# A change to a kernel

A Trainium2 kernel in raw Bass. Each change is traced through the code before it is run; then its result is given, and at the end why.

## The inputs

The reference program's inputs, by name, type and shape:

~~~text
x: float32 [2500, 256]
src: int32 [42500]
dst: int32 [42500]
edge_attr_256: float32 [42500, 256]
edge_attr_64: float32 [42500, 64]
edge_type_8: int32 [42500]
L0_gnn_W1: float32 [8, 256, 256]
L0_gnn_self_w1: float32 [256, 256]
L0_gnn_b1: float32 [256]
L0_gnn_W2: float32 [8, 256, 256]
L0_gnn_self_w2: float32 [256, 256]
L0_gnn_b2: float32 [256]
L1_gnn_W_edge: float32 [64, 64]
L1_gnn_W_n2m: float32 [128, 256]
L1_gnn_Wq: float32 [128, 128]
L1_gnn_bq: float32 [128]
L1_gnn_Wk: float32 [128, 128]
L1_gnn_bk: float32 [128]
L1_gnn_Wv: float32 [128, 128]
L1_gnn_bv: float32 [128]
L1_gnn_We: float32 [128, 64]
L1_gnn_Wskip: float32 [128, 128]
L1_gnn_bskip: float32 [128]
L1_gnn_Wbeta: float32 [1, 384]
L1_gnn_W_m2n: float32 [256, 128]
L2_gnn_W_l1: float32 [256, 256]
L2_gnn_b1: float32 [256]
L2_gnn_W_r1: float32 [256, 256]
L2_gnn_W_l2: float32 [256, 256]
L2_gnn_b2: float32 [256]
L2_gnn_W_r2: float32 [256, 256]
L3_gnn_W1: float32 [256, 256]
L3_gnn_b1: float32 [256]
L3_gnn_W2: float32 [256, 256]
L3_gnn_b2: float32 [256]
~~~

## The kernel

This version passes the check below. Parts that the changes do not touch are left out, as marked.

~~~python
import concourse.bass as bass
from concourse import mybir
from contextlib import ExitStack
F32 = mybir.dt.float32
BF16 = mybir.dt.bfloat16
I32 = mybir.dt.int32
ALU = mybir.AluOpType
ACT = mybir.ActivationFunctionType
AX = mybir.AxisListType
P = 128
N = 2500
E = 42500
D = 256
REL = 8
DM = 128
DR = 64
HEADS = 4
HC = DM // HEADS
NB = -(-N // P)
LAST = N - (NB - 1) * P
NPAD = NB * P
TILES = -(-E // P)
EP = TILES * P
COLS = TILES
CH = 3
TQ = TILES // CH
SLOTS = TILES + NB - 1
# ... lines 28 to 37 stand in the diff
WC = D + 1
SM_SCALE = float(HC) ** -0.5
BIASES = ["l0_b1", "l0_b2", "l1_qs", "l1_kv", "l2_b1", "l2_b2", "l3_b1", "l3_b2"]
EPS = 1e-5
SLOPE = 0.015
class At:
    def __init__(self, i, step, k):
        self.i, self.step, self.k = i, step, k
# ... lines 46 to 48 left out
    def of(self, ring):
        return self.k % ring
    @property
    def turn(self):
        return self.k // self.step if self.i is None else self.i + self.k // self.step
    def in_ring(self, ring):
        return self.k // ring if self.i is None else self.i * (self.step // ring) + self.k // ring
    def plus(self, d):
        return At(self.i, self.step, self.k + d)
def dyn(at):
    return bass.ds(at.n, 1)
def pipeline(eng, count, step, stages, beside=()):
    first, last = max(lead for lead, _ in stages), min(lead for lead, _ in stages)
# ... lines 62 to 65 left out
    for tick in range(-first, -last):
        for lead, body in stages:
# ... lines 68 to 76 left out
    for tick in range(turns * step - last, count - last):
        for lead, body in stages:
            if 0 <= tick + lead < count:
                body(At(None, step, tick + lead))
class Chain:
    def __init__(self, eng, sem):
        self.eng, self.sem, self.count, self.loop = eng, sem, 0, None
# ... lines 84 to 89 left out
    def step(self, ins):
        ins.then_inc(self.sem, 1)
        self.count += 1
    def link(self, ins):
        self.step(ins)
        self.after()
# ... lines 96 to 102 left out
def build(nc, a, out):
    top = ExitStack()
    def sb(name, shape, dt=F32, ctx=top):
        return ctx.enter_context(nc.sbuf_tensor(name, shape, dt))
    def sem(name):
        return top.enter_context(nc.semaphore(name))
    def dram(name, shape):
        return nc.dram_tensor(name, shape, F32, kind="Internal").ap()
    x = sb("x", [P, NB, D])
    h = sb("h", [P, NB, D])
    s = sb("s", [P, NB, D])
# ... lines 114 to 121 stand in the diff
    ones = sb("ones", [P, P])
    iota_s = sb("iota_s", [P, SLOTS])
    iota_t = sb("iota_t", [P, CH])
# ... lines 125 to 131 stand in the diff
    identb = sb("identb", [P, P], BF16)
    iota = sb("iota", [P, P])
    biases = sb("biases", [P, len(BIASES), D])
    small = sb("small", [P, 4, NB])
    ps = top.enter_context(nc.psum_tensor("ps", [P, 8, 512], F32))
    records = nc.dram_tensor("records", (EP, 4), I32, kind="Internal").ap()
    edge_sorted = dram("edge_sorted", (EP, DR + D))
    table0 = dram("table0", (NPAD * REL, D))
    table1 = dram("table1", (NPAD * REL, D))
    kv_table = dram("kv_table", (NPAD, 2 * DM))
    h_table = dram("h_table", (NPAD, D))
    h1_table = dram("h1_table", (NPAD, D))
# ... lines 144 to 153 stand in the diff
        with ExitStack() as ctx:
            first_next = sb("first_next", [P, 4], I32, ctx)
            block_of = sb("block_of", [P, COLS + 1], I32, ctx)
            block_f = sb("block_f", [P, COLS + 1], F32, ctx)
            breaks = sb("breaks", [P, COLS], F32, ctx)
            count = sb("count", [P, 1], F32, ctx)
            loaded, filled, iotas, x_cleared, x_loaded = (
                sem(f"in_{n}") for n in ("loaded", "filled", "iotas", "x_cleared", "x_loaded"))
            counted, total = sem("breaks_counted"), sem("breaks_total")
            with nc.Block() as block:
                @block.sync
                def _(sp):
                    sp.dma_start(rec_p[:, :, :].rearrange("p t c -> p (t c)"),
                                 a["records"][0:EP, :].rearrange("(p t) c -> p (t c)", p=P)).then_inc(loaded, 16)
                    sp.dma_start(first_next[:, :], a["records"][COLS:EP + 1:COLS, :]).then_inc(loaded, 16)
                    sp.wait_ge(x_cleared, 1)
                    sp.dma_start(x[:, 0:NB - 1, :], a["x"][0:(NB - 1) * P, :].rearrange("(b p) f -> p b f", p=P)).then_inc(x_loaded, 16)
                    sp.dma_start(x[0:LAST, NB - 1, :], a["x"][(NB - 1) * P:N, :]).then_inc(x_loaded, 16)
                    sp.dma_start(biases[:, :, :].rearrange("p k c -> p (k c)"), a["biases"].to_broadcast([P, len(BIASES) * D])).then_inc(x_loaded, 16)
                    load_weights(sp, w_rel, a["l0_w1"])
                    sp.wait_ge(x_loaded, 48)
                @block.gpsimd
                def _(pool):
                    pool.memset(x[:, NB - 1, :], 0.0).then_inc(x_cleared, 1)
                    pool.memset(ones[:, :], 1.0).then_inc(filled, 1)
                    pool.memset(ident[:, :], 1.0).then_inc(filled, 1)
                    pool.wait_ge(filled, 2)
                    pool.affine_select(out=ident[:, :], in_=ident[:, :], pattern=[[1, P]], compare_op=ALU.is_equal,
                                       fill=0.0, base=0, channel_multiplier=-1).then_inc(filled, 1)
                    pool.iota(iota[:, :], [[1, P]], 0, 0, allow_small_or_imprecise_dtypes=True).then_inc(iotas, 1)
                    pool.iota(iota_s[:, :], [[1, SLOTS]], 0, 0, allow_small_or_imprecise_dtypes=True).then_inc(iotas, 1)
                    pool.iota(iota_t[:, :], [[TQ, CH]], 0, 1, allow_small_or_imprecise_dtypes=True).then_inc(iotas, 1)
                @block.tensor
                def _(pe):
                    pe.wait_ge(filled, 3)
                    pe.wait_ge(counted, 1)
                    pe.matmul(ps[:, 0, 0:1], ones[:, :], count[:, :], start=True, stop=True).then_inc(total, 1)
                @block.vector
                def _(v):
# ... lines 193 to 199 stand in the diff
                    c.link(v.tensor_copy(block_f[:, :], block_of[:, :]))
                    c.link(v.tensor_tensor(breaks[:, :], block_f[:, 0:COLS], block_f[:, 1:], ALU.is_gt))
                    v.tensor_reduce(count[:, :], breaks[:, :], AX.X, ALU.add).then_inc(counted, 1)
                    v.wait_ge(total, 1)
                    c.step(v.tensor_scalar(unsorted[:, :], ps[0:1, 0, 0:1], 1.0, None, ALU.min))
    def sort_edges():
        RB = next(k for k in (3, 2, 1) if COLS % k == 0)
        BUCKETS = NB + 1
        with ExitStack() as ctx:
            block_of = sb("block_of2", [P, COLS], I32, ctx)
            block_f = sb("block_f2", [P, COLS], F32, ctx)
            hit, run, tmp, place, every = (sb(n, [P, COLS], F32, ctx) for n in ("hit", "run", "tmp", "place", "every"))
# ... lines 212 to 214 left out
            base = sb("base", [P, BUCKETS], F32, ctx)
            attr = sb("attr", [P, RB, DR + D], F32, ctx)
            rec = sb("rec", [P, RB, 4], I32, ctx)
            copied, tri_ready, totals_ready, prefix_ready, places_ready, rec_staged, tick = (
                sem(f"sort_{n}") for n in ("copied", "tri", "totals", "prefix", "places", "staged", "tick"))
# ... lines 220 to 225 left out
            with nc.Block() as block:
                @block.sync
                def _(sp):
# ... lines 229 to 233 left out
                    with sp.If(flag > 0):
                        columns = a["edge_attrs"].rearrange("(p t) f -> p t f", p=P)
# ... lines 236 to 275 left out
                def _(pe):
                    flag = is_unsorted(pe)
                    with pe.If(flag > 0):
                        pe.wait_ge(tri_ready, 1)
                        pe.wait_ge(totals_ready, 1)
                        pe.matmul(ps[:, 0, 0:BUCKETS], tri[:, :], tot[:, :], start=True, stop=True).then_inc(prefix_ready, 1)
                        pe.matmul(ps[:, 1, 0:BUCKETS], ones[:, :], tot[:, :], start=True, stop=True).then_inc(prefix_ready, 1)
                @block.vector
                def _(v):
                    flag = is_unsorted(v)
                    with v.If(flag > 0):
# ... lines 287 to 310 left out
                        v.tensor_copy(tmp[:, 0:1], place[:, 0:1]).then_inc(places_ready, 1)
    def make_slots():
        with ExitStack() as ctx:
            rt = sb("rt", [TQ, CH, P, 4], I32, ctx)
            first = sb("first", [TQ, CH], I32, ctx)
            start = sb("start", [TQ, CH], F32, ctx)
            fields = sb("fields", [TQ, 3, CH, P], F32, ctx)
            typ = sb("typ", [TQ, CH, P], F32, ctx)
            begun = sb("begun", [TQ, CH, SLOTS], F32, ctx)
# ... lines 320 to 327 stand in the diff
                    sp.dma_start(rt[:, :, :, :].rearrange("q c p f -> q c (p f)"),
                                 records.rearrange("(c q p) f -> q c (p f)", c=CH, q=TQ)).then_inc(loaded, 16)
                @block.tensor
                def _(pe):
                    pe.wait_ge(begun_ready, 1)
# ... lines 333 to 340 stand in the diff
                @block.vector
                def _(v):
                    c = chain
                    v.wait_ge(loaded, 16)
                    c.link(v.tensor_scalar(first[:, :], rt[:, :, 0, 0], LOG_P, None, ALU.logical_shift_right))
                    c.link(v.tensor_copy(start[:, :], first[:, :]))
                    c.link(v.tensor_scalar(start[:, :], start[:, :], float(NB - 1), None, ALU.min))
                    c.link(v.tensor_tensor(start[:, :], start[:, :], iota_t[0:TQ, :], ALU.add))
                    c.link(v.memset(start[0:1, 0:1], 1e9))
                    for k in range(CH):
                        ins = v.tensor_scalar(begun[:, k, :], iota_s[0:TQ, :], start[:, k:k + 1], None, ALU.is_ge)
                        c.step(ins) if k < CH - 1 else ins.then_inc(begun_ready, 1)
# ... lines 353 to 361 stand in the diff
                        ins = v.tensor_scalar(pick[:, k, :], tile[0:TQ, :], iota_t[0:TQ, k:k + 1], None, ALU.is_equal)
                        c.step(ins) if k < CH - 1 else ins.then_inc(pick_ready, 1)
# ... lines 364 to 375 stand in the diff
    stats = sb("stats", [P, NB, 6])
    x_measured, measured_tiles = sem("x_measured"), [0]
    normed, norm_tiles = sem("normed"), [0]
    def normalised(act, dest, b):
        return act.activation(dest, x[:, b, :].rearrange("p o c -> p (o c)"), ACT.Relu, bias=small[:, 3, b], scale=small[:, 2, b])
    def layernorm(name, write=True, measured=False, meanwhile=None, outputs=None):
        with ExitStack() as ctx:
# ... lines 383 to 385 left out
            with nc.Block() as block:
# ... lines 387 to 405 left out
                def _(act):
                    act.wait_ge(var_ready, nth)
                    act.activation(small[:, 1, :], small[:, 0, :], ACT.Sqrt).then_inc(std_ready, 1)
                    if write:
                        act.wait_ge(scale_ready, nth)
                        for b in range(NB):
                            act.activation(h[:, b, :], x[:, b, :], ACT.Relu, bias=small[:, 3, b:b + 1],
                                           scale=small[:, 2, b:b + 1]).then_inc(normed, 1)
                        norm_tiles[0] += NB
                if outputs is not None:
# ... lines 416 to 438 stand in the diff
    def onehot_maker(v, base):
# ... lines 440 to 465 stand in the diff
            act.wait_ge(added, base + t.plus(BANKS + 1).n)
            act.wait_ge(collected, base + t.plus(4).n)
            act.copy(into[:, block, 0:width], now[:, t.of(4):t.of(4) + 1, 0:width]).then_inc(collected, 1)
        return collect
    def clear_sums(v, base, into, width, cleared, count=2):
        if base == 0:
            v.sem_inc(added, BANKS)
            v.sem_inc(collected, 4)
        v.memset(now[:, 3, 0:width], 0.0).then_inc(cleared, 1)
        v.memset(into[:, :, 0:width], 0.0).then_inc(cleared, 1)
        v.wait_ge(cleared, count)
    tin_ready, turned_in, tin_turned = sem("tin_ready"), sem("tin_turned"), sem("turned_copied")
    multiplied = [sem(f"multiplied{k}") for k in range(5)]
# ... lines 479 to 485 left out
    def node_products(ctx, products):
        if not products:
            return (lambda sp: None), (), ()
        each, tiles, base = len(products), calls["tile"], calls[0]
# ... lines 490 to 495 left out
        work = {"pe": [], "dve": []}
# ... lines 497 to 499 left out
        def add_product(q, first, take, write):
            def before(i):
# ... lines 502 to 506 left out
            def turn_in(i):
                nc.tensor.wait_ge(tin_ready, before(i) + (tiles + 1))
                nc.tensor.wait_ge(tin_turned, before(i) + (tiles + 2))
                for k in range(2):
                    ins = nc.tensor.transpose(ps[:, turned_bank, k * P:(k + 1) * P], tin[:, k * P:(k + 1) * P], ident[:, :])
                ins.then_inc(turned_in, 1)
            def copy_turned(i):
                nc.vector.wait_ge(turned_in, before(i) + (tiles + 3))
                nc.vector.tensor_copy(tt[:, :], ps[:, turned_bank, 0:D]).then_inc(tin_turned, 1)
            def multiply(i):
                nc.tensor.wait_ge(weights_loaded, calls["weights"])
                nc.tensor.wait_ge(tin_turned, before(i) + (tiles + 3))
                nc.tensor.wait_ge(taken[0], before(i) + (base + 1))
                for k in range(2):
                    ins = nc.tensor.matmul(ps[:, product_bank, 0:D], tt[:, k * P:(k + 1) * P], weights[q][:, k, :],
                                           start=k == 0, stop=k == 1)
                ins.then_inc(multiplied[0], 1)
            def use_product(i):
                nc.vector.wait_ge(multiplied[0], before(i) + (base + 1))
# ... lines 526 to 531 stand in the diff
    gather_cleared, clearings = sem("gather_cleared"), [0]
    edge_in, tiles_loaded = [sem(f"edge_in{j}") for j in range(ERING)], [0]
    def load_tiles(sp, columns, buffer, used, base):
        flag = sp.value_load(unsorted[0:1, 0:1], min_val=0, max_val=1)
        def load_from(source):
            def load(t, wait):
                row = sp.value_load(tile_rows[0:1, dyn(t)])
                if wait and t.k % GRP == 0:
                    sp.wait_ge(used, base + t.plus(GRP - ERING).n)
                sp.dma_start(buffer[:, t.of(ERING), :], source[bass.ds(row, P), columns]).then_inc(edge_in[t.of(ERING)], 16)
            for j in range(ERING):
                load(At(None, ERING, j), False)
            with sp.Fori(1, SLOTS // ERING) as i:
                for j in range(ERING):
                    load(At(i, ERING, j), True)
        with sp.If(flag < 1):
# ... lines 548 to 566 stand in the diff
                    load(sp)
# ... lines 568 to 595 stand in the diff
            we_t = sb("we_t", [DR, DM], F32, ctx)
            w_e = sb("w_e", [DR, DM], F32, ctx)
            radial = sb("radial", [P, ERING, P], F32, ctx)
# ... lines 599 to 607 stand in the diff
                    sp.dma_start(w_edge[:, :], a["w_edge"]).then_inc(loaded, 16)
                    sp.dma_start(we_t[:, :], a["we_t"]).then_inc(loaded, 16)
                    load_weights(sp, w_rel, a["l0_w2"])
# ... lines 611 to 668 stand in the diff
                                      "mnew", "md", "r", "me", "ad", "p", "msg", "scaled"))
        e_got = [sem(f"att_e{g}") for g in range(GROUPS)]
        with ExitStack() as ctx:
            e_in = sb("e_in", [P, GROUPS, GRP, DM], F32, ctx)
            onehot_t = sb("onehot_t", [P, 8, P], F32, ctx)
            penalty = sb("penalty", [P, 8, P], BF16, ctx)
            kve = sb("kve", [P, 8, 2, DM], F32, ctx)
            prod = sb("prod", [P, 2, DM], F32, ctx)
# ... lines 677 to 686 left out
            with nc.Block() as block:
                @block.sync
                def _(sp):
                    for g in range(GROUPS):
                        sp.dma_start(e_in[:, g, :, :].rearrange("p s c -> p (s c)"), e_store[g * P:(g + 1) * P, :]).then_inc(e_got[g], 16)
                    with sp.Fori(1, SLOTS // RING) as i:
                        for g in range(GROUPS):
                            sp.wait_ge(kve_ready, (i - 1) * RING + (g + 1) * GRP)
                            sp.dma_start(e_in[:, g, :, :].rearrange("p s c -> p (s c)"),
# ... lines 696 to 706 stand in the diff
                                                bass.IndirectOffsetOnAxis(ap=cur[:, j:j + 1], axis=0)).then_inc(got[j], 16)
                    def add_edge_part(t):
                        pool.wait_ge(got[t.of(RING)], (t.turn + turn) * 16 + 16)
                        pool.wait_ge(e_got[t.of(RING) // GRP], t.turn * 16 + 16)
                        pool.wait_ge(msg_ready, t.plus(1).n)
                        e = e_in[:, t.of(RING) // GRP, t.of(GRP):t.of(GRP) + 1, :].to_broadcast([P, 2, DM])
                        pool.tensor_tensor(kve[:, t.of(8), :, :], ring[:, t.of(RING), 0:2 * DM].rearrange("p (a c) -> p a c", a=2),
                                           e, ALU.add).then_inc(kve_ready, 1)
                    def rescale(t):
                        pool.wait_ge(r_ready, t.plus(1).n)
                        pool.wait_ge(added, base + t.plus(BANKS).n)
                        pool.wait_ge(collected, base + t.plus(1).n)
# ... lines 719 to 723 left out
                def _(pe):
# ... lines 725 to 734 left out
                    def spread_scores(t):
# ... lines 736 to 741 left out
                        for head in range(HEADS):
                            ins = pe.matmul(bank[:, head * P:(head + 1) * P],
# ... lines 744 to 752 left out
                    def turn_onehot(t):
                        pe.wait_ge(hot, base + t.plus(1).n)
                        pe.wait_ge(pen_ready, t.plus(1).n)
                        pe.transpose(ps[:, 0, 0:P], onehot[:, t.of(RING), :], ident[:, :]).then_inc(turned, 1)
# ... lines 757 to 759 left out
                def _(act):
                    act.sem_inc(pen_ready, 1)
# ... lines 762 to 765 left out
                        act.wait_ge(ad_ready, t.plus(2).n)
                        act.activation(msg[:, t.of(4), :, HC], ad[:, t.of(4), :], ACT.Exp, scale=SM_SCALE).then_inc(p_ready, 1)
                    def copy_turned(t):
# ... lines 769 to 775 stand in the diff
                @block.vector
                def _(v):
                    clear_sums(v, base, acc, WM, cleared)
                    v.memset(mnew[:, 3, :], NEG).then_inc(mnew_ready, 1)
                    v.sem_inc(prod_ready, 2)
                    v.sem_inc(mx_ready, 2)
                    v.sem_inc(ad_ready, 1)
                    v.sem_inc(msg_ready, 8)
                    def multiply(t):
                        v.wait_ge(qx_ready, t.plus(1).n)
                        v.wait_ge(kve_ready, t.plus(1).n)
                        v.tensor_tensor(prod[:, t.of(2), :], kve[:, t.of(8), 0, :], ps[:, 2 + t.of(2), 0:DM], ALU.mult).then_inc(prod_ready, 1)
# ... lines 788 to 796 left out
                    def add(t):
# ... lines 798 to 819 left out
    def project(name, inputs, source, width, outs, weights=None, store=None, meanwhile=None, measure=False):
        kt = sum(w for _, w in inputs) // P
        tiles, stores = calls["tile"], calls["store"]
# ... lines 823 to 834 left out
        with ExitStack() as ctx:
# ... lines 836 to 838 left out
            with nc.Block() as block:
# ... lines 840 to 858 left out
                    def _(pool):
                        meanwhile(pool)
                def evacuate(eng, mine):
                    def body(t):
                        for k, (cols, engine, write, staged_out) in enumerate(outs):
                            if engine == mine:
                                eng.wait_ge(multiplied[k], chunk_done(k, t))
                                if staged_out:
                                    eng.wait_ge(stage_free[t.of(2)], (t.turn + stores) * 16 + 16)
                                write(eng, t, ps[:, bank(k, t), 0:cols]).then_inc(taken[k], 1)
                    return body
                @block.scalar
                def _(act):
                    if tiles == 0:
                        act.sem_inc(turned_in, 2)
                    def take_in(t):
                        act.wait_ge(turned_in, tiles + t.plus(1).n)
                        c = 0
                        for take, wide in inputs:
                            ins = take(act, dyn(t), tin[:, t.of(2), c:c + wide])
                            c += wide
                        ins.then_inc(tin_ready, 1)
                    pipeline(act, NB, 2, [(1, take_in), (0, evacuate(act, "act"))])
                @block.tensor
                def _(pe):
                    if calls["weights"]:
                        pe.wait_ge(weights_loaded, calls["weights"])
                    def turn_in(t):
                        pe.wait_ge(tin_ready, tiles + t.plus(1).n)
                        pe.wait_ge(tin_turned, tiles + t.plus(1).n)
                        for k in range(kt):
                            ins = pe.transpose(ps[:, t.of(2), k * P:(k + 1) * P], tin[:, t.of(2), k * P:(k + 1) * P], ident[:, :])
                        ins.then_inc(turned_in, 1)
                    def multiply(t):
                        pe.wait_ge(tin_turned, tiles + t.plus(3).n)
                        c = 0
                        for n, (cols, _, _, _) in enumerate(outs):
                            pe.wait_ge(taken[n], chunk_base[n] + t.plus(2 - copies).n)
                            for k in range(kt):
                                ins = pe.matmul(ps[:, bank(n, t), 0:cols], tt[:, t.of(2), k * P:(k + 1) * P], w[:, k, c:c + cols],
# ... lines 899 to 903 left out
                def _(v):
# ... lines 905 to 909 left out
                    def copy_turned(t):
                        v.wait_ge(turned_in, tiles + t.plus(3).n)
                        v.tensor_copy(tt[:, t.of(2), :], ps[:, t.of(2), 0:kt * P]).then_inc(tin_turned, 1)
# ... lines 913 to 936 left out
    def add_to_stage(other):
        def write(eng, t, psum):
            return eng.tensor_tensor(stage[:, t.of(2), 0:psum.shape[1]], psum, other[:, 0:psum.shape[1]], ALU.add)
        return write
    def on_all(fn):
        with nc.Block() as block:
# ... lines 943 to 949 stand in the diff
        with nc.Block() as block:
            @block.sync
            def _(sp):
                sp.dma_start(rows(table), array[:, :, 0:D]).then_inc(rows_written, 16)
                sp.wait_ge(rows_written, 16 * row_stores[0])
    def relational(layer, take, table, self_out=(), meanwhile=None):
        outs = [(2 * D, "dve" if k % 2 else "act", copy_to_stage(2 * k * D), True) for k in range(REL // 2)]
        project(f"rel{layer}", [(take, D)], None, (REL + 1) * D, outs + list(self_out), weights=w_rel,
                store=table.rearrange("(n r) f -> n (r f)", r=REL), meanwhile=meanwhile)
    def into(dest, other):
        return lambda v, b, psum: v.tensor_tensor(flat(dest, b), psum, flat(dest, b) if other is None else other, ALU.add)
    pool_added, pool_adds = sem("pool_added"), [0]
    def add_bias_to_x(name):
        def work(pool):
# ... lines 964 to 988 left out
    gather_sum(table1, 0, [(0, a["l0_w2"][:, REL * D:], lambda v, b, tin: v.tensor_scalar(tin[:, :], flat(h, b), 0.0, None, ALU.max),
                            into(x, None))],
               with_edges=True, loads=[(w_n2m, a["w_n2m"]), (w_cat, a["w_qskv_t"])])
# ... lines 992 to 1000 left out
            def _(pe):
                pe.wait_ge(weights_loaded, calls["weights"])
                for k in range(2):
                    pe.matmul(ps[:, k, :], w_n2m[:, 0, k * P:(k + 1) * P], w_cat[:, 0, :], start=True, stop=True).then_inc(product, 1)
            @block.scalar
            def _(act):
                for k in range(2):
                    act.wait_ge(product, k + 1)
                    act.copy(w_att[:, k, :], ps[:, k, :])
# ... lines 1010 to 1017 left out
        loaded, logit, sig = sem("beta_loaded"), sem("beta_logit"), sem("beta_sigmoid")
        with nc.Block() as block:
            @block.sync
            def _(sp):
                sp.dma_start(wbeta[:, :], a["wbeta"].to_broadcast([P, 3 * DM])).then_inc(loaded, 16)
            @block.scalar
            def _(act):
                act.wait_ge(logit, 1)
                act.activation(col[:, 3, :], col[:, 2, :], ACT.Sigmoid).then_inc(sig, 1)
# ... lines 1027 to 1076 left out
    before = norm_tiles[0]
# ... lines 1078 to 1098 left out
    of = {k: np.asarray(v) for k, v in inputs.items()}
# ... lines 1100 to 1108 left out
    features = np.concatenate([of["edge_attr_64"], of["edge_attr_256"]], axis=1)
# ... lines 1110 to 1128 left out
~~~

## The check

Each version is built for the chip and then run in the instruction-level simulator with its race detector on. The run must end, and the outputs must be finite and agree with the reference within bounds. A version can fail by a data race, a semaphore race, a deadlock, NaN or inf, wrong values, a read of memory that it has not written, or a refusal by the build. The simulator fills memory that was never written with NaN and refuses most reads of bytes that still belong to an earlier tile. The race detector takes semaphore waits and drains, with what follows from them, as order. Queue order serves between TensorE's matmuls and transposes, except in the row-tile case below; on another engine it does not order a compute instruction's write after an earlier compute instruction's read, whatever the distance. It also counts as data races, when nothing orders them, two engines on one PSUM bank and 32-partition quadrant, reads included; two matmuls from different row tiles of one tiling mode into one bank and quadrant; and two Pool instructions in which different Q7 cores both read or both write the same 16 partitions, the cores being counted from each operand's start partition. A wait on an engine's compute instruction covers its earlier compute instructions. Most reads of SBUF or PSUM bytes last written under another tensor's name are refused, padding included.

## Change 1, to the kernel above

~~~diff
--- before.py
+++ after.py
@@ -28,10 +28,14 @@
 RING = 16
 ERING = 8
 GRP = 4
+GRING = 32
+GSEMS = 16
+LEAD = GRING - NB
 TURNS = SLOTS // RING
 GROUPS = RING // GRP
 LOG_P = P.bit_length() - 1
 assert CH * TQ == TILES and TQ <= P and TURNS * RING == SLOTS
+assert GRING & (GRING - 1) == 0 and 0 < LEAD <= GSEMS and GRING >= RING
 NEG = -1e30
 FORGET = 4 * NEG
 HU = HC + 1
@@ -114,8 +118,10 @@
     sums = sb("sums", [P, NB, 2 * D])
     acc, esum = sums[:, :, 0:D], sums[:, :, D:]
     degree = sb("degree", [P, NB])
-    ring = sb("ring", [P, RING, D])
-    index = sb("index", [P, 2, SLOTS + RING])
+    ring = sb("ring", [P, GRING, D])
+    tile_index = sb("tile_index", [P, 2, TILES], I32)
+    ring_places = sb("ring_places", [1, SLOTS], I32)
+    index = sb("index", [P, SLOTS + RING])
     local = sb("local", [P, SLOTS])
     tile_rows = sb("tile_rows", [1, SLOTS], I32)
     unsorted = sb("unsorted", [1, 1], I32)
@@ -125,7 +131,7 @@
     blocks = sb("blocks", [1, SLOTS], I32)
     keep = sb("keep", [P, SLOTS])
     forget = sb("forget", [P, SLOTS])
-    now = sb("now", [P, 4, 2 * D])
+    now = sb("now", [P, 4, HEADS * HU])
     cur = sb("cur", [P, RING], I32)
     onehot = sb("onehot", [P, RING, P])
     ident = sb("ident", [P, P])
@@ -144,10 +150,13 @@
     e_store = dram("e_store", (SLOTS // GRP * P, GRP * DM))
     chain = Chain(nc.vector, sem("vector_chain"))
     got = [sem(f"got{j}") for j in range(RING)]
+    tile_got = [sem(f"tile_got{j}") for j in range(GSEMS)]
+    tiles_gathered = [0]
+    slot_hot, slot_summed, slot_added = sem("slot_hot"), sem("slot_product"), sem("slot_added")
+    slots_summed = [0]
     hot, summed, added, collected = sem("onehot_ready"), sem("slot_summed"), sem("sum_added"), sem("sum_collected")
     staged, gather_tick = sem("indices_staged"), sem("gather_tick")
     BANKS = 4
-    slots_done = [0]
     def rows(table):
         return table.rearrange("(b p) f -> p b f", p=P)
     def inspect():
@@ -193,7 +202,7 @@
                     c = chain
                     v.wait_ge(filled, 3)
                     c.step(v.tensor_copy(identb[:, :], ident[:, :]))
-                    c.step(v.memset(index[:, :, SLOTS:], 0.0))
+                    c.step(v.memset(index[:, SLOTS:], 0.0))
                     v.wait_ge(loaded, 32)
                     c.step(v.tensor_scalar(block_of[:, 0:COLS], rec_p[:, :, 0], LOG_P, None, ALU.logical_shift_right))
                     c.link(v.tensor_scalar(block_of[:, COLS:], first_next[:, 0:1], LOG_P, None, ALU.logical_shift_right))
@@ -320,8 +329,8 @@
             pick = sb("pick", [TQ, CH, SLOTS], F32, ctx)
             tile = sb("tile", [P, SLOTS], F32, ctx)
             block_f = sb("block_s", [P, SLOTS], F32, ctx)
-            loaded, begun_ready, tiles_ready, pick_ready, picked = (
-                sem(f"slots_{n}") for n in ("loaded", "begun", "tiles", "pick", "picked"))
+            loaded, begun_ready, tiles_ready, pick_ready, picked, fields_ready, turned = (
+                sem(f"slots_{n}") for n in ("loaded", "begun", "tiles", "pick", "picked", "fields", "turned"))
             with nc.Block() as block:
                 @block.sync
                 def _(sp):
@@ -333,8 +342,13 @@
                     for c in range(CH):
                         ins = pe.matmul(ps[:, 0, 0:SLOTS], ones[0:TQ, :], begun[:, c, :], start=c == 0, stop=c == CH - 1)
                     ins.then_inc(tiles_ready, 1)
+                    pe.wait_ge(fields_ready, 1)
+                    for k in range(2):
+                        for c in range(CH):
+                            ins = pe.matmul(ps[:, 4 + k, c * TQ:(c + 1) * TQ], fields[:, k, c, :], ident[0:TQ, 0:TQ], start=True, stop=True)
+                        ins.then_inc(turned, 1)
                     pe.wait_ge(pick_ready, 1)
-                    for k in range(3):
+                    for k in (1, 2):
                         for c in range(CH):
                             ins = pe.matmul(ps[:, 1 + k, 0:SLOTS], fields[:, k, c, :], pick[:, c, :], start=c == 0, stop=c == CH - 1)
                         ins.then_inc(picked, 1)
@@ -353,9 +367,9 @@
                     c.step(v.tensor_copy(fields[:, 1, :, :], rt[:, :, :, 1]))
                     c.step(v.tensor_copy(fields[:, 2, :, :], rt[:, :, :, 0]))
                     c.link(v.tensor_copy(typ[:, :, :], rt[:, :, :, 2]))
-                    c.step(v.scalar_tensor_tensor(fields[:, 0, :, :].rearrange("q c p -> q (c p)"),
-                                                  fields[:, 1, :, :].rearrange("q c p -> q (c p)"), float(REL),
-                                                  typ[:, :, :].rearrange("q c p -> q (c p)"), ALU.mult, ALU.add))
+                    v.scalar_tensor_tensor(fields[:, 0, :, :].rearrange("q c p -> q (c p)"),
+                                           fields[:, 1, :, :].rearrange("q c p -> q (c p)"), float(REL),
+                                           typ[:, :, :].rearrange("q c p -> q (c p)"), ALU.mult, ALU.add).then_inc(fields_ready, 1)
                     v.wait_ge(tiles_ready, 1)
                     c.link(v.tensor_copy(tile[:, :], ps[:, 0, 0:SLOTS]))
                     for k in range(CH):
@@ -364,12 +378,16 @@
                     c.link(v.tensor_tensor(block_f[:, :], iota_s[:, :], tile[:, :], ALU.subtract))
                     c.step(v.tensor_copy(blocks[:, :], block_f[0:1, :]))
                     c.step(v.tensor_scalar(tile_rows[:, :], tile[0:1, :], float(P), None, ALU.mult))
+                    c.link(v.tensor_copy(ring_places[:, :], tile[0:1, :]))
+                    c.step(v.tensor_scalar(ring_places[:, :], ring_places[:, :], GRING - 1, None, ALU.bitwise_and))
                     c.step(v.memset(keep[:, 0:1], 0.0))
                     c.link(v.tensor_tensor(keep[:, 1:], block_f[:, 1:], block_f[:, 0:SLOTS - 1], ALU.is_equal))
                     c.step(v.tensor_scalar(forget[:, :], keep[:, :], 1.0, -FORGET, ALU.subtract, ALU.mult))
-                    v.wait_ge(picked, 3)
-                    c.step(v.tensor_copy(index[:, 0, 0:SLOTS], ps[:, 1, 0:SLOTS]))
-                    c.step(v.tensor_copy(index[:, 1, 0:SLOTS], ps[:, 2, 0:SLOTS]))
+                    v.wait_ge(turned, 2)
+                    c.step(v.tensor_copy(tile_index[:, 0, :], ps[:, 4, 0:TILES]))
+                    c.step(v.tensor_copy(tile_index[:, 1, :], ps[:, 5, 0:TILES]))
+                    v.wait_ge(picked, 2)
+                    c.step(v.tensor_copy(index[:, 0:SLOTS], ps[:, 2, 0:SLOTS]))
                     c.step(v.scalar_tensor_tensor(local[:, :], block_f[:, :], -float(P), ps[:, 3, 0:SLOTS], ALU.mult, ALU.add))
     var_ready, std_ready, scale_ready = sem("var_ready"), sem("std_ready"), sem("scale_ready")
     norms = [0]
@@ -416,23 +434,25 @@
                     @block.sync
                     def _(sp):
                         outputs(sp)
-    def gather_rows(pool, table, first_turn):
-        with pool.Fori(0, SLOTS // RING) as i:
-            for g in range(GROUPS):
-                pool.wait_ge(staged, i * GROUPS + (first_turn // TURNS * (TURNS + 1) * GROUPS + g + 1))
-                pool.sem_inc(gather_tick, 1)
-                for j in range(g * GRP, (g + 1) * GRP):
-                    pool.indirect_dma_start(ring[:, j, 0:table.shape[1]], None, table,
-                                            bass.IndirectOffsetOnAxis(ap=cur[:, j:j + 1], axis=0)).then_inc(got[j], 16)
-    def index_stager(act, column, used, base):
+    def gather_rows(pool, table, column):
+        base, rows_before = slots_summed[0], tiles_gathered[0]
+        for t in range(TILES):
+            if t >= GRING:
+                pool.wait_ge(slot_summed, base + t - LEAD)
+            n = rows_before + t
+            if n >= GSEMS:
+                pool.wait_ge(tile_got[n % GSEMS], n // GSEMS * 16)
+            pool.indirect_dma_start(ring[:, t % GRING, 0:table.shape[1]], None, table,
+                                    bass.IndirectOffsetOnAxis(ap=tile_index[:, column, t:t + 1], axis=0)).then_inc(tile_got[n % GSEMS], 16)
+    def index_stager(act, used, base):
         for g in range(GROUPS):
-            act.copy(cur[:, g * GRP:(g + 1) * GRP], index[:, column, g * GRP:(g + 1) * GRP]).then_inc(staged, 1)
+            act.copy(cur[:, g * GRP:(g + 1) * GRP], index[:, g * GRP:(g + 1) * GRP]).then_inc(staged, 1)
         def stage(t):
             if t.k % GRP == GRP - 1:
                 act.wait_ge(used, base + t.plus(1).n)
                 g = t.of(RING) // GRP
                 act.copy(cur[:, g * GRP:(g + 1) * GRP],
-                         index[:, column, bass.ds(t.plus(RING - GRP + 1).n, GRP)]).then_inc(staged, 1)
+                         index[:, bass.ds(t.plus(RING - GRP + 1).n, GRP)]).then_inc(staged, 1)
         return stage
     def slot_block(eng, t):
         return bass.ds(eng.value_load(blocks[0:1, dyn(t)]), 1)
@@ -440,26 +460,29 @@
         def make_onehot(t):
             v.tensor_scalar(onehot[:, t.of(RING), :], iota[:, :], local[:, dyn(t)], None, ALU.is_equal).then_inc(hot, 1)
         return make_onehot
-    def slot_summer(pe, base, turn, more=None):
-        def sum_slot(t):
-            pe.wait_ge(got[t.of(RING)], (t.turn + turn) * 16 + 16)
-            pe.wait_ge(hot, base + t.plus(1).n)
-            pe.wait_ge(added, base + t.plus(1).n)
-            columns = [(0, ring[:, t.of(RING), 0:D])]
-            if more is not None:
-                columns.append((D, more(t)))
-            for c, values in columns:
-                ins = pe.matmul(ps[:, t.of(BANKS), c:c + values.shape[-1]], onehot[:, t.of(RING), :], values, start=True, stop=True)
-            ins.then_inc(summed, 1)
-        return sum_slot
-    def slot_adder(v, base, width):
-        def add_slot(t):
-            v.wait_ge(summed, base + t.plus(1).n)
-            v.wait_ge(added, base + t.plus(BANKS).n)
-            v.wait_ge(collected, base + t.plus(1).n)
-            v.scalar_tensor_tensor(now[:, t.of(4), 0:width], now[:, (t.k - 1) % 4, 0:width], keep[:, dyn(t)],
-                                   ps[:, t.of(BANKS), 0:width], ALU.mult, ALU.add).then_inc(added, 1)
-        return add_slot
+    def make_slot_onehot(v, s):
+        v.tensor_scalar(onehot[:, s % RING, :], iota[:, :], local[:, s:s + 1], None, ALU.is_equal).then_inc(slot_hot, 1)
+    def sum_slot(pe, base, rows_before, s, more=None):
+        if s < TILES:
+            n = rows_before + s
+            pe.wait_ge(tile_got[n % GSEMS], (n // GSEMS + 1) * 16)
+        place = bass.ds(pe.value_load(ring_places[0:1, s:s + 1]), 1)
+        pe.wait_ge(slot_hot, base + s + 1)
+        if base + s >= BANKS:
+            pe.wait_ge(slot_added, base + s + 1 - BANKS)
+        ins = pe.matmul(ps[:, s % BANKS, 0:D], onehot[:, s % RING, :], ring[:, place, 0:D].rearrange("p o c -> p (o c)"),
+                        start=True, stop=True)
+        if more is not None:
+            values = more(s)
+            ins = pe.matmul(ps[:, s % BANKS, D:D + values.shape[-1]], onehot[:, s % RING, :], values, start=True, stop=True)
+        ins.then_inc(slot_summed, 1)
+    def add_slot(v, base, into, width, s):
+        block = bass.ds(v.value_load(blocks[0:1, s:s + 1]), 1)
+        target = into[:, block, 0:width].rearrange("p o c -> p (o c)")
+        v.wait_ge(slot_summed, base + s + 1)
+        if base + s:
+            v.wait_ge(slot_added, base + s)
+        v.tensor_tensor(target, ps[:, s % BANKS, 0:width], target, ALU.add).then_inc(slot_added, 1)
     def slot_collector(act, base, into, width):
         def collect(t):
             block = slot_block(act, t)
@@ -526,6 +549,7 @@
                 write(nc.vector, bass.ds(i, 1), ps[:, product_bank, 0:D]).then_inc(taken[0], 1)
             work["pe"] += [(first + 1, turn_in), (first + 4, multiply)]
             work["dve"] += [(first, take_in), (first + 3, copy_turned), (first + 7, use_product)]
+        assert NB * RING <= SLOTS
         for q, (first, _, take, write) in enumerate(products):
             add_product(q, first, take, write)
         return load, work["pe"], work["dve"]
@@ -548,19 +572,24 @@
             load_from(a["edge_attrs"])
         with sp.If(flag > 0):
             load_from(edge_sorted)
+    def beside_slot(work, s):
+        for tick, body in work:
+            if s % RING == tick and s // RING < NB:
+                body(s // RING)
+    def pass_done():
+        slots_summed[0] += SLOTS
+        tiles_gathered[0] += TILES
     def gather_sum(table, column, products=(), with_edges=False, loads=()):
         width = 2 * D if with_edges else D
-        turn, base = slots_done[0] // RING, slots_done[0]
-        slots_done[0] += SLOTS
-        clearings[0] += 2
+        base, rows_before = slots_summed[0], tiles_gathered[0]
         with ExitStack() as ctx:
             load, pe_work, v_work = node_products(ctx, products)
             features = sb("features", [P, ERING, D], F32, ctx) if with_edges else None
             before = tiles_loaded[0] * 16
             tiles_loaded[0] += SLOTS // ERING if with_edges else 0
-            def edge_features(t):
-                nc.tensor.wait_ge(edge_in[t.of(ERING)], t.in_ring(ERING) * 16 + (before + 16))
-                return features[:, t.of(ERING), :]
+            def edge_features(s):
+                nc.tensor.wait_ge(edge_in[s % ERING], s // ERING * 16 + (before + 16))
+                return features[:, s % ERING, :]
             with nc.Block() as block:
                 @block.sync
                 def _(sp):
@@ -568,28 +597,31 @@
                     for dest, source in loads:
                         load_weights(sp, dest, source)
                     if with_edges:
-                        load_tiles(sp, slice(DR, DR + D), features, summed, base)
+                        load_tiles(sp, slice(DR, DR + D), features, slot_summed, base)
                 @block.gpsimd
                 def _(pool):
-                    gather_rows(pool, table, turn)
-                @block.scalar
-                def _(act):
-                    stager = index_stager(act, column, summed, base)
-                    act.wait_ge(gather_cleared, clearings[0])
-                    pipeline(act, SLOTS, RING, [(0, stager), (-1, slot_collector(act, base, sums, width))])
+                    gather_rows(pool, table, column)
                 @block.tensor
                 def _(pe):
-                    pipeline(pe, SLOTS, RING, [(0, slot_summer(pe, base, turn, edge_features if with_edges else None))], pe_work)
+                    for s in range(SLOTS):
+                        sum_slot(pe, base, rows_before, s, edge_features if with_edges else None)
+                        beside_slot(pe_work, s)
                 @block.vector
                 def _(v):
-                    clear_sums(v, base, sums, width, gather_cleared, clearings[0])
-                    pipeline(v, SLOTS, RING, [(2, onehot_maker(v, base)), (0, slot_adder(v, base, width))], v_work)
+                    chain.link(v.memset(sums[:, :, 0:width], 0.0))
+                    make_slot_onehot(v, 0)
+                    make_slot_onehot(v, 1)
+                    for s in range(SLOTS):
+                        if s + 2 < SLOTS:
+                            make_slot_onehot(v, s + 2)
+                        add_slot(v, base, sums, width, s)
+                        beside_slot(v_work, s)
+        pass_done()
     def gather_sum_and_project_edges(table, column):
-        turn, base = slots_done[0] // RING, slots_done[0]
-        slots_done[0] += SLOTS
+        base, rows_before = slots_summed[0], tiles_gathered[0]
         tiles_loaded[0] += SLOTS // ERING
-        cleared, loaded, turned, copied, projected, kept, w_product, w_ready = (
-            sem(f"edge_{n}") for n in ("cleared", "w_loaded", "turned", "turned_copied", "projected", "kept", "w_product", "w_ready"))
+        loaded, turned, copied, projected, kept, w_product, w_ready = (
+            sem(f"edge_{n}") for n in ("w_loaded", "turned", "turned_copied", "projected", "kept", "w_product", "w_ready"))
         stored = [sem(f"edge_stored{g}") for g in range(2)]
         with ExitStack() as ctx:
             w_edge = sb("w_edge", [DR, DR], F32, ctx)
@@ -599,9 +631,6 @@
             attr_t = sb("attr_t", [DR, 4, P], F32, ctx)
             e_out = sb("e_out", [P, 2, 2, GRP * DM], F32, ctx)
             PAIR = 2 * GRP
-            def pair_rows(t):
-                first = t.i * (RING // GRP * P) + t.k // PAIR * 2 * P if t.i is not None else t.k // PAIR * 2 * P
-                return bass.ds(first, 2 * P)
             with nc.Block() as block:
                 @block.sync
                 def _(sp):
@@ -611,58 +640,69 @@
                     load_tiles(sp, slice(0, P), radial, turned, 0)
                 @block.gpsimd
                 def _(pool):
-                    gather_rows(pool, table, turn)
+                    gather_rows(pool, table, column)
                 @block.tensor
                 def _(pe):
                     pe.wait_ge(loaded, 32)
                     pe.matmul(ps[0:DR, 7, 0:DM], w_edge[:, :], we_t[:, :], start=True, stop=True).then_inc(w_product, 1)
                     pe.wait_ge(w_ready, 1)
-                    def turn_attr(t):
-                        pe.wait_ge(edge_in[t.of(ERING)], t.in_ring(ERING) * 16 + 16)
-                        pe.wait_ge(copied, t.plus(1).n)
-                        pe.transpose(ps[:, 4 + t.of(2), 0:P], radial[:, t.of(ERING), :], ident[:, :]).then_inc(turned, 1)
-                    def project_attr(t):
-                        pe.wait_ge(copied, t.plus(3).n)
-                        pe.wait_ge(kept, t.plus(1).n)
-                        pe.matmul(ps[:, 6 + t.of(2), 0:DM], attr_t[:, t.of(4), :], w_e[:, :],
+                    def turn_attr(s):
+                        pe.wait_ge(edge_in[s % ERING], s // ERING * 16 + 16)
+                        if s >= 2:
+                            pe.wait_ge(copied, s - 1)
+                        pe.transpose(ps[:, 4 + s % 2, 0:P], radial[:, s % ERING, :], ident[:, :]).then_inc(turned, 1)
+                    def project_attr(s):
+                        pe.wait_ge(copied, s + 1)
+                        if s >= 2:
+                            pe.wait_ge(kept, s - 1)
+                        pe.matmul(ps[:, 6 + s % 2, 0:DM], attr_t[:, s % 4, :], w_e[:, :],
                                   start=True, stop=True).then_inc(projected, 1)
-                    pipeline(pe, SLOTS, RING, [(2, turn_attr), (0, project_attr),
-                                               (0, slot_summer(pe, base, turn, lambda t: ones[:, 0:1]))])
+                    turn_attr(0)
+                    turn_attr(1)
+                    for s in range(SLOTS):
+                        if s + 2 < SLOTS:
+                            turn_attr(s + 2)
+                        project_attr(s)
+                        sum_slot(pe, base, rows_before, s, lambda s: ones[:, 0:1])
                 @block.scalar
                 def _(act):
                     act.wait_ge(w_product, 1)
                     act.copy(w_e[:, :], ps[0:DR, 7, 0:DM]).then_inc(w_ready, 1)
-                    stager = index_stager(act, column, summed, base)
-                    act.wait_ge(cleared, 2)
+                    def copy_turned(s):
+                        act.wait_ge(turned, s + 1)
+                        if s >= 4:
+                            act.wait_ge(projected, s - 3)
+                        act.copy(attr_t[:, s % 4, :], ps[0:DR, 4 + s % 2, 0:P]).then_inc(copied, 1)
+                    def keep_projected(s):
+                        act.wait_ge(projected, s + 1)
+                        g = s // PAIR % 2
+                        if s % PAIR == 0 and s >= 2 * PAIR:
+                            act.wait_ge(stored[g], s // (2 * PAIR) * 16)
+                        act.copy(e_out[:, g, s // GRP % 2, s % GRP * DM:(s % GRP + 1) * DM], ps[:, 6 + s % 2, 0:DM]).then_inc(kept, 1)
+                        if s % PAIR == PAIR - 1:
+                            act.wait_ge(kept, s + 1)
+                            first = s // PAIR * 2 * P
+                            act.dma_start(e_store[first:first + 2 * P, :].rearrange("(g p) n -> p g n", g=2), e_out[:, g, :, :]).then_inc(stored[g], 16)
+                    copy_turned(0)
+                    copy_turned(1)
+                    for s in range(SLOTS):
+                        if s + 2 < SLOTS:
+                            copy_turned(s + 2)
+                        keep_projected(s)
                     for g in range(2):
-                        act.sem_inc(stored[g], 16)
-                    def store(t):
-                        if t.k % PAIR == PAIR - 1:
-                            g = t.k // PAIR % 2
-                            act.wait_ge(kept, t.plus(3).n)
-                            act.dma_start(e_store[pair_rows(t), :].rearrange("(g p) n -> p g n", g=2), e_out[:, g, :, :]).then_inc(stored[g], 16)
-                    pipeline(act, SLOTS, RING, [(0, stager), (0, store), (-1, slot_collector(act, base, sums, WC))])
-                    for g in range(2):
-                        act.wait_ge(stored[g], 16 * (SLOTS // PAIR // 2 + 1))
+                        act.wait_ge(stored[g], 16 * (SLOTS // PAIR // 2))
                 @block.vector
                 def _(v):
-                    clear_sums(v, base, sums, WC, cleared)
-                    v.sem_inc(copied, 2)
-                    v.sem_inc(kept, 2)
-                    def copy_turned(t):
-                        v.wait_ge(turned, t.plus(1).n)
-                        v.tensor_copy(attr_t[:, t.of(4), :], ps[0:DR, 4 + t.of(2), 0:P]).then_inc(copied, 1)
-                    def keep_projected(t):
-                        v.wait_ge(projected, t.plus(1).n)
-                        if t.k % PAIR == 0:
-                            v.wait_ge(stored[t.k // PAIR % 2], t.in_ring(2 * PAIR) * 16 + 16)
-                        v.tensor_copy(e_out[:, t.k // PAIR % 2, t.k // GRP % 2, t.of(GRP) * DM:(t.of(GRP) + 1) * DM],
-                                      ps[:, 6 + t.of(2), 0:DM]).then_inc(kept, 1)
-                    pipeline(v, SLOTS, RING, [(2, onehot_maker(v, base)), (2, copy_turned), (0, keep_projected),
-                                              (0, slot_adder(v, base, WC))])
+                    chain.link(v.memset(sums[:, :, 0:WC], 0.0))
+                    make_slot_onehot(v, 0)
+                    make_slot_onehot(v, 1)
+                    for s in range(SLOTS):
+                        if s + 2 < SLOTS:
+                            make_slot_onehot(v, s + 2)
+                        add_slot(v, base, sums, WC, s)
+        pass_done()
     def attention():
-        turn, base = slots_done[0] // RING, slots_done[0]
-        slots_done[0] += SLOTS
+        turn, base = 0, 0
         (cleared, turned, ot_ready, pen_ready, qx_ready, kve_ready, prod_ready, alpha_ready, scored, mx_ready,
          mnew_ready, md_ready, r_ready, me_ready, ad_ready, p_ready, msg_ready, scaled) = (
             sem(f"att_{n}") for n in ("cleared", "turned", "ot", "pen", "qx", "kve", "prod", "alpha", "scored", "mx",
@@ -696,11 +736,10 @@
                                          e_store[bass.ds(i * (P * GROUPS) + g * P, P), :]).then_inc(e_got[g], 16)
                 @block.gpsimd
                 def _(pool):
-                    groups = turn // TURNS * (TURNS + 1) * GROUPS
                     def gather(t):
                         if t.k % GRP == 0:
                             at = t.i * GROUPS if t.i is not None else 0
-                            pool.wait_ge(staged, at + (groups + t.k // GRP + 1))
+                            pool.wait_ge(staged, at + (t.k // GRP + 1))
                             pool.sem_inc(gather_tick, 1)
                         j = t.of(RING)
                         pool.indirect_dma_start(ring[:, j, 0:2 * DM], None, kv_table,
@@ -769,7 +808,7 @@
                         act.wait_ge(turned, t.plus(1).n)
                         act.copy(onehot_t[:, t.of(8), :], ps[:, 0, 0:P]).then_inc(ot_ready, 1)
                         act.activation(penalty[:, t.of(8), :], ps[:, 0, 0:P], ACT.Copy, scale=-NEG, bias=NEG).then_inc(pen_ready, 1)
-                    stager = index_stager(act, 1, kve_ready, 0)
+                    stager = index_stager(act, kve_ready, 0)
                     act.wait_ge(cleared, 2)
                     pipeline(act, SLOTS, RING, [(4, copy_turned), (1, stager), (-8, slot_collector(act, base, acc, WM)),
                                                 (-4, weights), (-1, old_factor)])
@@ -943,7 +982,7 @@
             @block.vector
             def _(v):
                 fn(chain, v)
-    stage = ring[:, :, :].rearrange("p r c -> p (r c)").rearrange("p (j n) -> p j n", j=2)
+    stage = ring[:, 0:RING, :].rearrange("p r c -> p (r c)").rearrange("p (j n) -> p j n", j=2)
     rows_written, row_stores = sem("rows_written"), [0]
     def store_rows(table, array):
         row_stores[0] += 1
~~~

### Trace

**Step 1. Inventory, in diff order.**
- Constants: GRING=32, GSEMS=16, LEAD=GRING-NB.
- Tensors: `ring` doubled, `tile_index` I32, `ring_places` I32, `index` now 2-D, `now` cut to HEADS*HU=132.
- Semaphores: `tile_got` x16, `slot_hot`, `slot_summed`, `slot_added`; the Python counter `slots_done` removed.
- `inspect`: memset of `index[:, SLOTS:]`.
- `make_slots`: PE transposes fields 0 and 1 into banks 4 and 5. The picks shrink to banks 2 and 3. `fields_ready`, `turned`, `ring_places` and `tile_index` are new.
- `gather_rows` unrolled over 333 tiles; the stager loses `column`.
- `make_slot_onehot`, `sum_slot` and `add_slot` replace the piped versions, adding straight into `sums`.
- `beside_slot` and `pass_done` are new. `gather_sum` loses its scalar stream.
- Edge pass: `copy_turned` and `keep_projected` move to ScalarE.
- `attention`: turn=base=0, `staged` counted from 0. `stage` views `ring[:, 0:RING]`.

**Step 2. Constants.** E=42500 gives TILES=333, TQ=111, NB=20, SLOTS=352, TURNS=22. LEAD=12, so `0 < LEAD <= GSEMS` holds. NB*RING=320 <= 352 holds.

**Step 3. `make_slots` order.** The vector stream increments `fields_ready` on the `scalar_tensor_tensor`. That also covers the earlier copies into fields 1 and 2, and its own inputs are covered by the link on `typ`. PE then writes `ps[:, 4 + k, c * TQ:(c + 1) * TQ]`, columns 0..332, inside one 512-column bank. Does each `start=True` destroy the previous piece? The Trainium skill says `first_mm` clears bits and not data, and nothing accumulates here, so all three pieces survive. Cycle: PE gives `tiles_ready` before it waits `fields_ready`, and the vector engine gives `fields_ready` before it waits `tiles_ready`. None. Vector reads of banks 4 and 5 follow `turned` 2, while PE is writing banks 2 and 3.

**Step 4. Values.** Records are read as `(c q p)`, so tile t=c*111+q. Output column c*111+q holds `fields[q,k,c,:]` over partitions, which is edge p of tile t. Field 0 is src*8+type and field 1 is src, matching columns 0 and 1. `index` comes from bank 2 (field 1), the column that attention used before. `ring_places`: link on the copy, then `bitwise_and` with 31 on I32. The Trainium skill has bit operations exact on the 32-bit lane.

**Step 5. Ring reuse.** `start[t]` is at most 19+t, so tile(s) lies between s-19 and s. Gather t overwrites tile t-32, whose last reader is at most slot t-13. `pool.wait_ge(slot_summed, base + t - LEAD)` demands t-12 slots, which is 0..t-13. For t=32 that is 20 slots (0..19), and tile 0 can be read last by slot 19. Exact, not one short. For t=332 it is 320 slots, and tile 300 is last read by slot 319. Can it lock? Slot s waits for gather s at most, which needs slot s-13. No.

**Step 6. `tile_got`.** DMA n waits for `n // 16 * 16` before issue, so two DMAs never share a semaphore in flight. Second pass: rows_before=333, n%16=13. Earlier users 13, 29, ..., 317 number 20, giving 320, and the wait is 20*16=320. PE waits 336 for it. Slots 333..351 have no wait, but slots 0..332 already waited for every tile on the same engine.

**Step 7. Banks and one-hots.** PE waits `slot_added` >= base+s-3 before bank s%4, so slot s-4 has been added. The vector engine makes one-hot s+2 after `add_slot(s-1)`, which waited for s slots summed. Its slot in `onehot` was read by s-14. 352 increments per pass fit `base`.

**Step 8. Is the read-modify-write of `sums` ordered?** Consecutive slots often share a block. `v.wait_ge(slot_added, base + s)` waits for the previous add, and the memset is linked. With width 512 the two matmuls fill one bank, and the increment sits on the later one. Only `ps` is in PSUM in the add, so the operands are legal.

**Step 9. Edge features.** Loads at group start s wait for `slot_summed` >= base+s-4 and overwrite slots s-8..s-5. Correct. The edge pass keeps `turned` with base 0.

**Step 10. Edge pass on ScalarE.** Start: copies 0 and 1, then copy 2, keep 0. PE: turn 0, 1, then turn 2 (copied >= 1), project 0. Middle s=100: `copy_turned(102)` needs projected >= 99, slot 98 inclusive, which PE issued earlier. `project_attr(100)` needs kept >= 99. No cycle. Buffer 102%4 was read by slot 98. `e_out`: s=16 waits `stored[0]` >= 16, the store of s=7; s=24 waits `stored[1]` >= 16. 44 stores, 22 per semaphore, final wait 352. Before each DMA `act.wait_ge(kept, s + 1)` orders the copies. Rows s//8*256 match the old pairs. Bank 7 is rewritten by project 1 only after `w_ready`.

**Step 11. Node products.** `beside_slot` calls body(i) for i=0..19 with an integer. PE's turn at first+1 waits for the vector tick first, whose add needs only slot `first` summed. Multiply at first+4 waits for the copy at first+3, and use at first+7 waits for that multiply. All point backward. The `first` values other than the printed 0 of the `table1` call, and the body of `before`, are left out.

**Step 12. Attention after removals.** Does anything lose its initial credit? `clear_sums` with base 0 now gives `added` 4 and `collected` 4 inside attention. ScalarE waits `cleared` 2 before its collector, so its increments of `collected` follow the vector engine's. `now[:, 3]` is memset before use. `got`, `staged` and `hot` are now used by attention alone and begin at 0, matching turn=0, base=0 and `at + (t.k // GRP + 1)`. The last stage reads index columns 364..367 of 368.

**Step 13. Dynamic operands.** `ring[:, place, 0:D]` is a register-held moving operand on PE, with one partition step and a contiguous row. Every place holds a gathered tile. The target in `add_slot` resembles the old collector's.

**Step 14. Space.** Growth: ring +16384, index -1472, tile_index +2664, ring_places +1408, now -6080, a net +12904 bytes. Printed persistent tensors, with `stats`, come to about 170.4 thousand bytes. `make_slots` adds 23576, giving about 194 thousand against about 212,800. The homes of `w_rel` and `rec_p` are left out. A separate `w_rel` of 18432 would bring this to about 212.4 thousand, just inside, and more could overflow. The total cannot be formed.

**Step 15. Weighing.** No printed line gives a race, lock or wrong count. The riskiest new access is the gather into `ring[:, t % GRING]`, closed by the wait for `base + t - LEAD`, which is exact. The remaining risk is unseen SBUF residents, then the build's handling of many register loads. The forecast is a pass.

Verdict before the run: it passes the check (chance of passing: 79 in 100).

### Result

The version passed the check.

## Why change 1 passed

A near version failed with a semaphore race:

~~~text
SemaphoreRace: PE (I-2595) waits for semaphore $117 tile_got0 >= 16, which can be met by Pool (I-1281) (incremented it to 16) and also by Pool (I-1329) (incremented it to 32): on hardware the wait may pass after either.
~~~

From that version to this one:

~~~diff
--- before.py
+++ after.py
@@ -441,4 +441,6 @@
                 pool.wait_ge(slot_summed, base + t - LEAD)
             n = rows_before + t
+            if n >= GSEMS:
+                pool.wait_ge(tile_got[n % GSEMS], n // GSEMS * 16)
             pool.indirect_dma_start(ring[:, t % GRING, 0:table.shape[1]], None, table,
                                     bass.IndirectOffsetOnAxis(ap=tile_index[:, column, t:t + 1], axis=0)).then_inc(tile_got[n % GSEMS], 16)
~~~

The easiest place to break is the sharing of 16 `tile_got` semaphores by 333 gathers per pass. The first ring wait comes only at t=32, `pool.wait_ge(slot_summed, base + t - LEAD)`, so nothing about the ring holds back gathers 0 to 31. Gathers 0 and 16 both increment `tile_got0`.

The near version lacks `pool.wait_ge(tile_got[n % GSEMS], n // GSEMS * 16)`. Its message says PE's wait for `tile_got0 >= 16` can be met by Pool I-1281, which brings it to 16, or by Pool I-1329, which brings it to 32. By those values they are the gathers n=0 and n=16.

With the line, gather 16 is issued only after `tile_got0` has reached 16, so gather 0 alone can meet PE's wait. Pass two continues the count: n=333 uses semaphore 13 after 20 earlier users, Pool waits for 320 and PE for 336.

The deciding rule stands in the message. The Trainium skill's DMA page gives the chip's reason: a DMA's 16 increments come from engines that finish independently, so two DMAs in flight on one semaphore can fill the count before the earlier one has landed. It asks for one semaphore per in-flight slot, which the added wait enforces.

The trace in hindsight. The forecast was right. Step 6 decided it: it quoted the `n // 16 * 16` wait, concluded that two DMAs never share a semaphore in flight, and carried the count over the pass boundary (20 users, 320, 336). Step 5's ring bound also recounts: tile t-32 is last read by slot t-13 at most, and the wait covers slots 0 to t-13. Step 15 named the ring overwrite as the riskiest access, while the near failure lay in Step 6's wait. Step 14's doubt about space rested on the left-out homes of `w_rel` and `rec_p`; the build settles it. Step 11 rested on left-out `first` and `before` values, and the run found no fault there.

To carry over. When many DMAs rotate over a smaller set of semaphores and each is waited for by its own count, check that each DMA is issued only after the previous user of its semaphore has reached its full count. A wait that protects the destination buffer may start later than the first reuse of a semaphore.
